# A change to a kernel

A Trainium2 kernel in raw Bass. Each change is traced through the code before it is run; then its result is given, and at the end why.

## The inputs

From the reference program:

~~~python
kernel_name = 'mk_dlrm_tower_d1_rec_r8_547c8e'
~~~

The reference program's inputs, by name, type and shape:

~~~text
r_bottom_output: float32 [512, 128]
ids: int32 [512, 26]
tbl_0: float32 [125000, 128]
tbl_1: float32 [1000, 128]
tbl_2: float32 [1000, 128]
tbl_3: float32 [12500, 128]
tbl_4: float32 [1000, 128]
tbl_5: float32 [12500, 128]
tbl_6: float32 [12500, 128]
tbl_7: float32 [12500, 128]
tbl_8: float32 [1250, 128]
tbl_9: float32 [12500, 128]
tbl_10: float32 [12500, 128]
tbl_11: float32 [12500, 128]
tbl_12: float32 [1250, 128]
tbl_13: float32 [1250, 128]
tbl_14: float32 [12500, 128]
tbl_15: float32 [1250, 128]
tbl_16: float32 [1000, 128]
tbl_17: float32 [1000, 128]
tbl_18: float32 [1000, 128]
tbl_19: float32 [1250, 128]
tbl_20: float32 [1000, 128]
tbl_21: float32 [1000, 128]
tbl_22: float32 [1250, 128]
tbl_23: float32 [1250, 128]
tbl_24: float32 [1000, 128]
tbl_25: float32 [1000, 128]
W_top1: float32 [479, 512]
b_top1: float32 [512]
W_top2: float32 [512, 256]
b_top2: float32 [256]
W_top3: float32 [256, 1]
~~~

## The kernel

This version passes the check below.

~~~python
from contextlib import ExitStack
import concourse.bass as bass
from concourse import mybir
F32 = mybir.dt.float32
F32R = mybir.dt.float32r
I32 = mybir.dt.int32
I16 = mybir.dt.int16
ALU = mybir.AluOpType
ACT = mybir.ActivationFunctionType
B = 512
D = 128
TABLES = 26
NF = TABLES + 1
LANES = 128
TILES = B // LANES
Q = 4
QP = 32
FP = 28
U = LANES // Q
LOOKED_UP = [1, 2, 4, 8, 16, 17, 18, 12, 20, 21, 24, 25]
LONG = [8, 12]
NL = len(LOOKED_UP)
GATHERED = [i for i in range(TABLES) if i not in LOOKED_UP]
NG = len(GATHERED)
SLOTS = [i + 1 for i in GATHERED + LOOKED_UP] + [0]
GROUP = 4
GROUPS = [range(a, min(a + GROUP, NG)) for a in range(0, NG, GROUP)]
TURNS = len(GROUPS)
FIRST_TILES = 3
KP = 125
KCS = (8, 10)
MAX_KC = max(KCS)
MAX_HALF = MAX_KC // 2
SPREAD = 112
DELTAS = NF // 2
ZG = 9
ZC = NF // ZG
ZK = ZG * DELTAS
H1, H2 = 512, 256
M1, M2 = H1 // 128, H2 // 128
UNIT = 16
UNITS = U // UNIT
BANKS = 2
GPS = 3
TOP = 3
LOOK = 4
WARM_UP = 3
WARM_ON = 2
OH_RING = 4
PARTS = 2
PART = B // PARTS
HL_RING = 2
LAST = TILES - 1
RAW_RING = 4
FIRST = 4
FAR_RING = 3
def group(t, g):
    slots = GROUPS[g]
    return range(slots[0], NG + 1) if g == TURNS - 1 and t >= FIRST_TILES else slots
def looked_up(j):
    return FIRST_TILES * LANES if j == 0 else B
def slot_of(j):
    return NG + j
def chunks(j):
    return KCS[1] if LOOKED_UP[j] in LONG else KCS[0]
def base_column(j):
    return 1 if LOOKED_UP[j] in LONG else 0
def work_order():
    order = []
    behind = {2: (0, 0), 3: (0, 1), 5: (0, 2), 6: (0, 3), 7: (1, 0), 8: (1, 1)}
    order += [("compare", 0, 0)]
    for j in range(NL - 2):
        order += [("compare", j + 1, 0), ("look", j, 0)]
        if j in behind:
            order.append(("turn", *behind[j]))
    order.append(("compare", NL - 1, 0))
    order += [("part", NL - 2, 0), ("part", NL - 2, 1), ("part", NL - 1, 0), ("part", NL - 1, 1), ("turn", 1, 2),
              ("bottom", 0, 0), ("turn", 1, 3), ("gram", 0), ("turn", 2, 0), ("part", NL - 2, 2), ("part", NL - 2, 3),
              ("part", NL - 1, 2), ("part", NL - 1, 3), ("pairs", 0), ("bottom", 0, 1), ("gram", 1), ("turn", 2, 1),
              ("l1", 0, 0), ("l1", 0, 1), ("turn", 2, 2), ("l1", 0, 2), ("l1", 0, 3), ("turn", 2, 3), ("pairs", 1),
              ("bottom", 1, 0), ("l2", 0), ("gram", 2), ("bottom", 1, 1), ("l1", 1, 0), ("l1", 1, 1), ("turn", 3, 0),
              ("l1", 1, 2), ("l1", 1, 3), ("pairs", 2), ("turn", 3, 1), ("l2", 1), ("bottom", 2, 0), ("bottom", 2, 1),
              ("l1", 2, 0), ("l1", 2, 1), ("turn", 3, 2), ("turn", 3, 3), ("bottom", 3, 0), ("gram", 3), ("l1", 2, 2),
              ("l1", 2, 3), ("l2", 2), ("pairs", 3), ("bottom", 3, 1), ("l1", 3, 0), ("l1", 3, 1), ("columns", 0),
              ("l1", 3, 2), ("l1", 3, 3), ("l2", 3, 0), ("l2", 3, 1), ("l3", 3)]
    order = [step if len(step) == 3 else (*step, 0) for step in order]
    return order
ORDER = work_order()
USES = [s for s in ORDER if s[0] in ("turn", "pairs", "l2", "columns", "l3")]
def bank(step, i, part=0):
    return USES.index((step, i, part)) % BANKS
def gram_bank(t, unit):
    return (UNITS * t + unit) % GPS
def top_bank(n):
    return GPS + (n + 1) % TOP
def look_bank(j):
    return (j - NL + 2) % LOOK
def spread_bank(j):
    return LOOK + j if j < 2 else look_bank(j)
def part_bank(j, samples):
    return look_bank(j) + 2 * samples
def paired(j):
    return j % 2 == 1
def by_act(j):
    return 0 < j < NL - 2 and (paired(j) or j >= FIRST)
def act_made(j):
    return sum(by_act(i) for i in range(j + 1))
def turn_count(t, g):
    return TURNS * t + g + 1
def tower(nc, bottom, ids, ids_t, ids_16, tables, w1, b1, w2, b2, b2_row, w3, w3_row, out):
    ctx = ExitStack()
    with ctx:
        def sb(name, shape, dt=F32):
            return ctx.enter_context(nc.sbuf_tensor(name, shape, dt))
        def sem(name):
            return ctx.enter_context(nc.semaphore(name))
        with (nc.sbuf_tensor("ids_b", [128, NL - FIRST, B], I16) as ids_b, nc.sbuf_tensor("far", [KP, FAR_RING, B], F32) as far,
              nc.sbuf_tensor("away", [KP, B], F32) as away, nc.sbuf_tensor("idt_h", [NL, B], I16) as idt_h,
              nc.sbuf_tensor("idt_i", [NL, B], I32) as idt_i, nc.sbuf_tensor("idt", [128, B], F32R) as idt,
              nc.sbuf_tensor("pick", [128, FIRST], F32R) as pick):
            pass
        gram = sb("gram", [128, 2, NF, U])
        pairs = sb("pairs", [128, NF - 1 + DELTAS, QP])
        zt = sb("zt", [ZK, 2, ZC, LANES])
        h1 = sb("h1", [128, 2, M1, LANES])
        h2 = sb("h2", [128, M2, LANES])
        biased = sb("biased", [128, H2])
        weighted = sb("weighted", [128, H2])
        z = sb("z", [128, NF * DELTAS])
        y = sb("y", [128, LAST])
        y_rows = sb("y_rows", [LAST, LANES])
        y_last = sb("y_last", [1, LANES])
        ids_sb = sb("ids_sb", [128, TILES * TABLES], I32)
        bot = sb("bot", [128, B])
        rows = sb("rows", [128, TILES, NG + 1, D])
        emb = sb("emb", [128, TILES, LANES, FP])
        raw = sb("raw", [KP, RAW_RING, MAX_KC * D])
        hi = sb("hi", [KP, HL_RING, MAX_KC * D], F32R)
        lo = sb("lo", [KP, HL_RING, MAX_KC * D], F32R)
        onehot = sb("onehot", [KP, OH_RING, MAX_HALF, B], F32R)
        row_i = sb("row_i", [KP, len(KCS)], I32)
        scrap = sb("scrap", [KP, 1])
        neg_row = sb("neg_row", [KP, len(KCS)])
        ident = sb("ident", [128, 128])
        w1z = sb("w1z", [ZK, ZC, H1])
        w1b = sb("w1b", [128, H1])
        w2_sb = sb("w2_sb", [128, M1, H2])
        w3_sb = sb("w3_sb", [128, M2])
        b1_sb = sb("b1_sb", [128, M1])
        b2_sb = sb("b2_sb", [128, M2])
        w3_rows = sb("w3_rows", [128, H2])
        b2_rows = sb("b2_rows", [128, H2])
        ring = ctx.enter_context(nc.psum_tensor("ring", [128, BANKS, 512], F32))
        acc = ctx.enter_context(nc.psum_tensor("acc", [128, GPS + TOP, 512], F32))
        ids_in = sem("ids_in")
        bot_in = sem("bot_in")
        w1z_in = sem("w1z_in")
        w2_in = sem("w2_in")
        w1b_in = sem("w1b_in")
        first_raw_in = sem("first_raw_in")
        raw_in = [sem(f"raw_in{k}") for k in range(RAW_RING)]
        rows_in = [[sem(f"rows_in{t}_{g}") for g in range(TURNS)] for t in range(TILES)]
        out_done = sem("out_done")
        ident_set = sem("ident_set")
        ones_set = sem("ones_set")
        row_set = sem("row_set")
        row_ready = sem("row_ready")
        hi_ready = sem("hi_ready")
        lo_ready = sem("lo_ready")
        idb_in = [sem(f"idb_in{k}") for k in range((NL - FIRST) // 2)]
        idt_in = sem("idt_in")
        idt_zero = sem("idt_zero")
        idt_ready = sem("idt_ready")
        idt_stored = sem("idt_stored")
        pick_ready = sem("pick_ready")
        first_ready = sem("first_ready")
        ids_spread = sem("ids_spread")
        far_ready = sem("far_ready")
        away_ready = sem("away_ready")
        oh_dve = sem("oh_dve")
        oh_first = sem("oh_first")
        oh_act = sem("oh_act")
        oh_late = sem("oh_late")
        oh_used = sem("oh_used")
        part_done = sem("part_done")
        emb_part = sem("emb_part")
        turned = sem("turned")
        emb_look = sem("emb_look")
        emb_bot = sem("emb_bot")
        emb_turned = sem("emb_turned")
        gram_done = sem("gram_done")
        cut_act = sem("cut_act")
        cut_dve = sem("cut_dve")
        pairs_ready = sem("pairs_ready")
        z_ready = sem("z_ready")
        pairs_done = sem("pairs_done")
        zt_ready = sem("zt_ready")
        l1_done = sem("l1_done")
        h1_ready = sem("h1_ready")
        l2_done = sem("l2_done")
        h2_act = sem("h2_act")
        h2_dve = sem("h2_dve")
        h2_biased = sem("h2_biased")
        y_ready = sem("y_ready")
        y_turned = sem("y_turned")
        y_copied = sem("y_copied")
        l3_done = sem("l3_done")
        y_last_ready = sem("y_last_ready")
        block = ctx.enter_context(nc.Block())
        @block.sync
        def _(sp):
            def load_rows(j, c0, c1, landed):
                table = tables[LOOKED_UP[j]].rearrange("(p k) d -> p (k d)", k=chunks(j))
                for p0, p1 in ((0, SPREAD), (SPREAD, KP)):
                    sp.dma_start(raw[p0:p1, j % RAW_RING, c0 * D:c1 * D],
                                 table[p0:p1, c0 * D:c1 * D]).then_inc(landed, 16)
            def load_ids(k):
                sp.dma_start(ids_b[:, 2 * k:2 * k + 2, :].rearrange("p j b -> p (j b)"),
                             ids_16[FIRST + 2 * k:FIRST + 2 * k + 2, :].rearrange("j b -> (j b)").unsqueeze(0)
                             .broadcast_to([128, 2 * B])).then_inc(idb_in[k], 16)
            sp.dma_start(idt_i[:], ids_t).then_inc(idt_in, 16)
            load_rows(0, 0, chunks(0) // 2, first_raw_in)
            load_rows(0, chunks(0) // 2, chunks(0), raw_in[0])
            load_rows(1, 0, chunks(1), raw_in[1])
            load_rows(2, 0, chunks(2), raw_in[2])
            load_rows(3, 0, chunks(3), raw_in[3])
            sp.wait_ge(idt_stored, 16)
            load_ids(0)
            for j in range(RAW_RING, NL):
                sp.wait_ge(lo_ready, 2 * (j - RAW_RING + 1))
                load_rows(j, 0, chunks(j), raw_in[j % RAW_RING])
                if j % 2 and (j - 3) // 2 < len(idb_in):
                    load_ids((j - 3) // 2)
                if j == NL // 2 - 2:
                    sp.dma_start(bot[:], bottom).then_inc(bot_in, 16)
            sp.wait_ge(oh_used, 2 * (NL - 4))
            sp.dma_start(w1b[:], w1[ZC * ZK:, :]).then_inc(w1b_in, 16)
            sp.dma_start(b1_sb[:], b1).then_inc(w1z_in, 16)
            sp.dma_start(b2_sb[:], b2).then_inc(w2_in, 16)
            sp.dma_start(w3_sb[:], w3).then_inc(w2_in, 16)
            sp.dma_start(b2_rows[:], b2_row.broadcast_to([128, H2])).then_inc(w2_in, 16)
            sp.dma_start(w3_rows[:], w3_row.broadcast_to([128, H2])).then_inc(w2_in, 16)
            sp.dma_start(w1z[:, 0, :], w1[0:ZK, :]).then_inc(w1z_in, 16)
            sp.wait_ge(oh_used, 2 * (NL - 3))
            for c in range(1, ZC):
                sp.dma_start(w1z[:, c, :], w1[c * ZK:(c + 1) * ZK, :]).then_inc(w1z_in, 16)
            sp.wait_ge(oh_used, 2 * (NL - 3) + 1)
            sp.dma_start(w2_sb[:], w2.rearrange("(c k) n -> k c n", c=M1)).then_inc(w2_in, 16)
            sp.wait_ge(y_copied, 1)
            sp.dma_start(out[0:LAST * LANES, :].rearrange("(t p) o -> t (p o)", p=LANES), y_rows[:]).then_inc(out_done, 16)
            sp.wait_ge(y_last_ready, 1)
            sp.dma_start(out[LAST * LANES:, :].rearrange("b o -> o b"), y_last[:]).then_inc(out_done, 16)
            sp.wait_ge(out_done, 16 * 2)
        @block.gpsimd
        def _(pool):
            for a, n in enumerate(KCS):
                nc.gpsimd.iota(row_i[:, a:a + 1], pattern=[[1, 1]], base=0, channel_multiplier=n).then_inc(row_set, 1)
            pool.wait_ge(ones_set, 1)
            nc.gpsimd.affine_select(out=ident[:], in_=ident[:], compare_op=ALU.is_equal, fill=0.0, base=0,
                                    pattern=[[-1, 128]], channel_multiplier=1).then_inc(ident_set, 1)
            pool.wait_ge(ids_in, 16)
            for t in range(TILES):
                for g in range(TURNS):
                    for slot in group(t, g):
                        table = (GATHERED + LOOKED_UP)[slot]
                        col = t * TABLES + table
                        nc.gpsimd.indirect_dma_start(
                            out=rows[:, t, slot, :], out_offset=None, in_=tables[table],
                            in_offset=bass.IndirectOffsetOnAxis(ap=ids_sb[:, col:col + 1], axis=0),
                        ).then_inc(rows_in[t][g], 16)
        @block.scalar
        def _(act):
            def split(j, half=0):
                if j >= HL_RING:
                    act.wait_ge(oh_used, 2 * (j - HL_RING + 1))
                if j == 0:
                    each = chunks(0) // 2 * D
                    act.wait_ge(raw_in[0] if half else first_raw_in, 32)
                    part = slice(half * each, (half + 1) * each)
                    nc.scalar.copy(hi[:, 0, part], raw[:, 0, part]).then_inc(hi_ready, 1)
                    return
                act.wait_ge(raw_in[j % RAW_RING], 32 * (j // RAW_RING + 1))
                nc.scalar.copy(hi[:, j % HL_RING, 0:chunks(j) * D], raw[:, j % RAW_RING, 0:chunks(j) * D]
                               ).then_inc(hi_ready, 2)
            def difference(j):
                if j < FIRST:
                    act.wait_ge(ids_spread, j + 1)
                    of = acc[0:KP, spread_bank(j), 0:looked_up(j)]
                else:
                    act.wait_ge(idb_in[(j - FIRST) // 2], 16)
                    of = ids_b[0:KP, j - FIRST, :]
                if j >= FAR_RING:
                    act.wait_ge(oh_dve, 2 * (j - FAR_RING + 1))
                c = base_column(j)
                nc.scalar.activation(far[:, j % FAR_RING, 0:looked_up(j)], of, ACT.Identity,
                                     bias=neg_row[:, c:c + 1]).then_inc(far_ready, 1)
            act.dma_start(ids_sb[:], ids).then_inc(ids_in, 16)
            act.wait_ge(row_ready, 1)
            nc.scalar.activation(scrap[:], neg_row[:, 0:1], ACT.Abs)
            for step, t, part in ORDER:
                if step == "compare":
                    if t == 0:
                        difference(0)
                        act.wait_ge(idt_ready, 1)
                        act.dma_start(ids_16, idt_h[:]).then_inc(idt_stored, 16)
                        split(0, 0)
                        difference(1)
                        split(0, 1)
                    elif t < HL_RING:
                        split(t)
                    if by_act(t):
                        if act_made(t) > 1:
                            act.wait_ge(oh_act, act_made(t) - 1)
                        act.wait_ge(far_ready, t + 1)
                        nc.scalar.activation(away[:], far[:, t % FAR_RING, :], ACT.Abs).then_inc(away_ready, 1)
                        act.wait_ge(away_ready, act_made(t))
                        n = 2 * t
                        if n >= OH_RING:
                            act.wait_ge(oh_used, n - OH_RING + 1)
                        nc.scalar.activation(onehot[:, n % OH_RING, 0, :], away[:], ACT.Relu,
                                             bias=1.0, scale=-1.0).then_inc(oh_act, 1)
                    if 0 < t < NL - 1:
                        difference(t + 1)
                elif step == "look":
                    if t + HL_RING < NL:
                        split(t + HL_RING)
                    if paired(t):
                        first, b = slot_of(t - 1), look_bank(t - 1)
                        act.wait_ge(oh_used, 2 * (t + 1))
                        tiles = FIRST_TILES if t == 1 else TILES
                        nc.scalar.copy(emb[:, 0:tiles, :, first:first + 2],
                                       acc[:, b:b + 2, 0:tiles * LANES].rearrange("d j (t p) -> d t p j", t=tiles)
                                       ).then_inc(emb_look, 1 if t == 1 else 2)
                        if t == 1:
                            nc.scalar.copy(emb[:, tiles:, :, first + 1],
                                           acc[:, b + 1, tiles * LANES:].rearrange("d (t p) -> d t p", p=LANES)
                                           ).then_inc(emb_look, 1)
                    if t == NL // 2:
                        act.wait_ge(bot_in, 16)
                        nc.scalar.copy(emb[:, :, :, NF - 1].rearrange("d t (u q) -> d t q u", q=Q),
                                       bot[:].rearrange("d (t q u) -> d t q u", t=TILES, q=Q)).then_inc(emb_bot, 1)
                elif step == "part":
                    samples, half = divmod(part, 2)
                    if (t, part) == (NL - 2, 1):
                        act.wait_ge(part_done, 1)
                        nc.scalar.copy(emb[:, 0:TILES // PARTS, :, slot_of(t)],
                                       acc[:, part_bank(t, 0), 0:PART].rearrange("d (t p) -> d t p", p=LANES)
                                       ).then_inc(emb_part, 1)
                    if (t, half) == (NL - 1, 1):
                        if samples == 0:
                            act.wait_ge(part_done, 2)
                            for i in range(TILES // PARTS):
                                nc.scalar.copy(emb[:, i, :, slot_of(t)],
                                               acc[:, part_bank(t, 0), i * LANES:(i + 1) * LANES]).then_inc(emb_part, 1)
                            continue
                        first, b = slot_of(NL - 2), part_bank(NL - 2, samples)
                        act.wait_ge(part_done, samples + 2)
                        nc.scalar.copy(emb[:, samples * TILES // PARTS:(samples + 1) * TILES // PARTS, :, first:first + 2],
                                       acc[:, b:b + 2, 0:PART].rearrange("d j (t p) -> d t p j", p=LANES)
                                       ).then_inc(emb_part, 1)
                elif step == "turn":
                    act.wait_ge(turned, turn_count(t, part))
                    b = bank(step, t, part)
                    slots = group(t, part)
                    n = len(slots)
                    nc.scalar.copy(emb[:, t, :, slots[0]:slots[0] + n],
                                   ring[:, b, 0:n * LANES].rearrange("d (p f) -> d p f", f=n)
                                   ).then_inc(emb_turned, 1)
                elif step == "gram":
                    if t >= 2:
                        act.wait_ge(pairs_ready, 2 * (t - 1))
                    act.wait_ge(gram_done, t * UNITS + 1)
                    nc.scalar.copy(gram[:, t % 2, :, 0:UNIT].rearrange("p g u -> p u g"),
                                   acc[:, gram_bank(t, 0), 0:UNIT * NF].rearrange("p (u g) -> p u g", g=NF)
                                   ).then_inc(cut_act, 1)
                elif step == "pairs":
                    if t >= 2:
                        act.wait_ge(l1_done, 2 * (t - 1))
                    act.wait_ge(pairs_done, t + 1)
                    b = bank(step, t)
                    nc.scalar.copy(zt[:, t % 2, :, :], ring[0:ZK, b, 0:ZC * LANES].rearrange("k (c p) -> k c p", c=ZC)
                                   ).then_inc(zt_ready, 1)
                elif step == "l1":
                    if t == 0:
                        act.wait_ge(w1z_in, 16 * (ZC + 1))
                    if t >= 2:
                        act.wait_ge(l2_done, t - 1)
                    half, m = divmod(part, M1 // 2)
                    if m == 0:
                        continue
                    act.wait_ge(l1_done, 2 * t + half + 1)
                    for n in range(M1 // 2):
                        m = M1 // 2 * half + n
                        nc.scalar.activation(h1[:, t % 2, m, :], acc[:, top_bank(2 * t + half), n * LANES:(n + 1) * LANES],
                                             ACT.Relu, bias=b1_sb[:, m:m + 1]).then_inc(h1_ready, 1)
                elif step == "l2" and (t, part) == (LAST, 0):
                    b = bank(step, t, part)
                    act.wait_ge(w2_in, 16 * 5)
                    act.wait_ge(l2_done, LAST + 1)
                    nc.scalar.activation(h2[:, 0, :], ring[:, b, 0:LANES], ACT.Relu,
                                         bias=b2_sb[:, 0:1]).then_inc(h2_act, 1)
                elif step == "columns":
                    act.wait_ge(y_turned, 1)
                    nc.scalar.copy(y_rows[:], ring[0:LAST, bank(step, t), 0:LANES]).then_inc(y_copied, 1)
                elif step == "l3":
                    act.wait_ge(l3_done, 1)
                    nc.scalar.copy(y_last[:], ring[0:1, bank(step, t), 0:LANES]).then_inc(y_last_ready, 1)
        @block.vector
        def _(dve):
            nc.vector.memset(ident[:], 1.0).then_inc(ones_set, 1)
            nc.vector.memset(idt[:].bitcast(F32), 0.0).then_inc(idt_zero, 1)
            dve.wait_ge(row_set, len(KCS))
            nc.vector.tensor_scalar(neg_row[:], row_i[:], -1.0, None, ALU.mult).then_inc(row_ready, 1)
            dve.wait_ge(ident_set, 1)
            nc.vector.tensor_copy(pick[:], ident[:, 0:FIRST]).then_inc(pick_ready, 1)
            dve.wait_ge(idt_in, 16)
            dve.wait_ge(idt_zero, 1)
            nc.vector.tensor_copy(idt[0:NL, :], idt_i[:]).then_inc(first_ready, 1)
            nc.vector.tensor_copy(idt_h[:], idt_i[:]).then_inc(idt_ready, 1)
            def rest(t, half):
                start, end = half * chunks(t) // 2 * D, (half + 1) * chunks(t) // 2 * D
                dve.wait_ge(hi_ready, 2 * t + half + 1)
                if t >= HL_RING:
                    dve.wait_ge(oh_used, 2 * (t - HL_RING + 1))
                nc.vector.tensor_tensor(lo[:, t % HL_RING, start:end], raw[:, t % RAW_RING, start:end],
                                        hi[:, t % HL_RING, start:end].bitcast(F32),
                                        ALU.subtract).then_inc(lo_ready, 1)
            for step, t, part in ORDER:
                if step == "compare":
                    dve.wait_ge(far_ready, t + 1)
                    for half in range(2):
                        n = 2 * t + half
                        if n >= OH_RING:
                            dve.wait_ge(oh_used, n - OH_RING + 1)
                        for k in range(1 if by_act(t) and half == 0 else 0, chunks(t) // 2):
                            c = half * chunks(t) // 2 + k
                            of = slice(0, looked_up(t) if t < NL - 2 else PART)
                            ins = nc.vector.tensor_scalar(onehot[:, n % OH_RING, k, of], far[:, t % FAR_RING, of], float(c),
                                                          None, ALU.is_equal)
                            if n == 0 and k < chunks(t) // 2 - 1:
                                ins.then_inc(oh_first, 1)
                        ins.then_inc(oh_dve, 1)
                        rest(t, half)
                    if t == NL - 1:
                        for n in range(2 * (NL - 2), 2 * NL):
                            j, half = divmod(n, 2)
                            for k in range(chunks(j) // 2):
                                c = half * chunks(j) // 2 + k
                                ins = nc.vector.tensor_scalar(onehot[:, n % OH_RING, k, PART:], far[:, j % FAR_RING, PART:],
                                                              float(c), None, ALU.is_equal)
                            ins.then_inc(oh_late, 1)
                elif step == "gram":
                    if t >= 2:
                        dve.wait_ge(pairs_ready, 2 * (t - 1))
                    dve.wait_ge(gram_done, t * UNITS + 2)
                    nc.vector.tensor_copy(gram[:, t % 2, :, UNIT:2 * UNIT].rearrange("p g u -> p u g"),
                                          acc[:, gram_bank(t, 1), 0:UNIT * NF].rearrange("p (u g) -> p u g", g=NF)
                                          ).then_inc(cut_dve, 1)
                    dve.wait_ge(cut_dve, t + 1)
                    dve.wait_ge(cut_act, t + 1)
                    if t:
                        dve.wait_ge(z_ready, t)
                    nc.vector.transpose(pairs[:, 0:NF - 1, :], gram[:, t % 2, 1:NF, :]).then_inc(pairs_ready, 1)
                    nc.vector.transpose(pairs[:, NF - 1:, :], gram[:, t % 2, 0:DELTAS, :]).then_inc(pairs_ready, 1)
                    dve.wait_ge(pairs_ready, 2 * (t + 1))
                    if t:
                        dve.wait_ge(pairs_done, t)
                    start = pairs[:, 0, 0:1]
                    picked = bass.AP(start.tensor, start.offset, [list(start.ap[0]), [QP + 1, NF], [QP, DELTAS]])
                    nc.vector.tensor_copy(z[:].rearrange("p (g e) -> p g e", g=NF), picked).then_inc(z_ready, 1)
                elif step == "l2" and t < LAST:
                    if t == 0:
                        dve.wait_ge(w2_in, 16 * 5)
                    if t:
                        dve.wait_ge(y_ready, t)
                    dve.wait_ge(l2_done, t + 1)
                    nc.vector.tensor_tensor(biased[:], ring[:, bank(step, t), 0:H2], b2_rows[:],
                                            ALU.add).then_inc(h2_biased, 1)
                    dve.wait_ge(h2_biased, t + 1)
                    nc.vector.scalar_tensor_tensor(weighted[:], biased[:], 0.0, w3_rows[:], ALU.max, ALU.mult,
                                                   accum_out=y[:, t:t + 1]).then_inc(y_ready, 1)
                elif step == "l2" and part == 1:
                    dve.wait_ge(l2_done, LAST + 2)
                    nc.vector.tensor_scalar(h2[:, 1, :], ring[:, bank(step, t, 1), 0:LANES],
                                            b2_sb[:, 1:2], 0.0, ALU.add, ALU.max).then_inc(h2_dve, 1)
        @block.tensor
        def _(pe):
            def wait_emptied(step, t, part=0):
                n = USES.index((step, t, part))
                if n < BANKS:
                    return
                was, i, g = USES[n - BANKS]
                if was == "turn":
                    pe.wait_ge(emb_turned, turn_count(i, g))
                elif was == "pairs":
                    pe.wait_ge(zt_ready, i + 1)
                elif was == "l2" and i < LAST:
                    pe.wait_ge(h2_biased, i + 1)
                elif was == "l2":
                    pe.wait_ge(h2_dve if g else h2_act, 1)
                elif was == "columns":
                    pe.wait_ge(y_copied, 1)
            def warm(count):
                for n in range(count):
                    nc.tensor.matmul(acc[:, look_bank(0), 0:LANES], ident[:], ident[:], start=True, stop=True)
            pe.wait_ge(ident_set, 1)
            warm(WARM_UP)
            for step, t, part in ORDER:
                b = bank(step, t, part) if step in ("turn", "pairs", "l2", "columns", "l3") else None
                if step == "compare":
                    if t > 0:
                        continue
                    pe.wait_ge(pick_ready, 1)
                    pe.wait_ge(first_ready, 1)
                    for n in range(FIRST):
                        nc.tensor.matmul(acc[:, spread_bank(n), 0:looked_up(n)], pick[:, n:n + 1].broadcast_to([128, 128]),
                                         idt[:, 0:looked_up(n)], start=True, stop=True).then_inc(ids_spread, 1)
                    warm(WARM_ON)
                elif step == "look":
                    if t >= LOOK:
                        pe.wait_ge(emb_look, (t - LOOK) // 2 * 2 + 2)
                    for half in range(2):
                        n = 2 * t + half
                        if n > 0:
                            pe.wait_ge(oh_dve, n + 1)
                        pe.wait_ge(hi_ready, n + 1)
                        for part_of in (hi, lo):
                            if part_of is lo:
                                pe.wait_ge(lo_ready, n + 1)
                            each = chunks(t) // 2
                            for i in range(each):
                                if n == 0 and part_of is hi:
                                    if i < each - 1:
                                        pe.wait_ge(oh_first, i + 1)
                                    else:
                                        pe.wait_ge(oh_dve, 1)
                                k = (i + 1) % each if half == 0 and by_act(t) else i
                                c = each * half + k
                                if part_of is hi and c == 0 and by_act(t):
                                    pe.wait_ge(oh_act, act_made(t))
                                mm = nc.tensor.matmul(acc[:, look_bank(t), 0:looked_up(t)], part_of[:, t % HL_RING, c * D:(c + 1) * D],
                                                      onehot[:, n % OH_RING, k, 0:looked_up(t)],
                                                      start=(half == 0 and i == 0 and part_of is hi),
                                                      stop=(half == 1 and i == each - 1 and part_of is lo))
                        mm.then_inc(oh_used, 1)
                elif step == "part":
                    samples, half = divmod(part, 2)
                    b = part_bank(t, samples)
                    if half == 0:
                        pe.wait_ge(emb_look, NL - 4 + 2 * samples)
                    n = 2 * t + half
                    if samples == 0:
                        pe.wait_ge(oh_dve, n + 1)
                        pe.wait_ge(hi_ready, n + 1)
                    else:
                        pe.wait_ge(oh_late, n - 2 * (NL - 2) + 1)
                    each = chunks(t) // 2
                    for part_of in (hi, lo):
                        if samples == 0 and part_of is lo:
                            pe.wait_ge(lo_ready, n + 1)
                        for i in range(each):
                            k = (i + 1) % each if half == 0 and by_act(t) else i
                            c = each * half + k
                            if samples == 0 and part_of is hi and c == 0 and by_act(t):
                                pe.wait_ge(oh_act, act_made(t))
                            mm = nc.tensor.matmul(acc[:, b, 0:PART], part_of[:, t % HL_RING, c * D:(c + 1) * D],
                                                  onehot[:, n % OH_RING, k, samples * PART:(samples + 1) * PART],
                                                  start=(half == 0 and i == 0 and part_of is hi),
                                                  stop=(half == 1 and i == each - 1 and part_of is lo))
                    if (t, half) == (NL - 1, 1) or (t, part) == (NL - 2, 1):
                        mm.then_inc(part_done, 1)
                elif step == "turn":
                    wait_emptied(step, t, part)
                    slots = group(t, part)
                    pe.wait_ge(rows_in[t][part], 16 * len(slots))
                    turn = ring[:, b, 0:len(slots) * LANES].rearrange("d (p f) -> d p f", f=len(slots))
                    for n, slot in enumerate(slots):
                        mm = nc.tensor.transpose(turn[:, :, n], rows[:, t, slot, :],
                                                 ident[:])
                    mm.then_inc(turned, 1)
                elif step == "gram":
                    if t == 0:
                        pe.wait_ge(emb_bot, 1)
                    pe.wait_ge(emb_part, t + 2 if t < TILES // PARTS else 4)
                    pe.wait_ge(emb_turned, turn_count(t, TURNS - 1))
                    for k in range(U):
                        unit, at = divmod(k, UNIT)
                        n = UNITS * t + unit
                        if n == 1 and at == 0:
                            pe.wait_ge(emb_part, 3)
                        if n == GPS - 1 and at == 0:
                            pe.wait_ge(emb_part, 4)
                        if n >= GPS and at == 0:
                            i, half = divmod(n - GPS, UNITS)
                            pe.wait_ge(cut_dve if half else cut_act, i + 1)
                        for q in range(Q):
                            one = emb[:, t, Q * k + q, 0:NF]
                            mm = nc.tensor.matmul(acc[QP * q:QP * q + NF, gram_bank(t, unit), at * NF:(at + 1) * NF],
                                                  one, one, start=True, stop=True)
                        if at == UNIT - 1:
                            mm.then_inc(gram_done, 1)
                elif step == "pairs":
                    wait_emptied(step, t)
                    pe.wait_ge(z_ready, t + 1)
                    for c in range(ZC):
                        mm = nc.tensor.transpose(ring[0:ZK, b, c * LANES:(c + 1) * LANES],
                                                 z[:, c * ZK:(c + 1) * ZK], ident[:])
                    mm.then_inc(pairs_done, 1)
                elif step == "bottom":
                    n = 2 * t + part
                    if n == 0:
                        pe.wait_ge(w1b_in, 16)
                    if n == 2:
                        pe.wait_ge(emb_part, 4)
                    if n >= TOP:
                        pe.wait_ge(h1_ready, M1 // 2 * (n - TOP + 1))
                    for m in range(M1 // 2):
                        c = M1 // 2 * part + m
                        nc.tensor.matmul(acc[:, top_bank(n), m * LANES:(m + 1) * LANES], w1b[:, c * 128:(c + 1) * 128],
                                         bot[:, t * LANES:(t + 1) * LANES], start=(m == 0), stop=False)
                elif step == "l1":
                    half, m = divmod(part, M1 // 2)
                    if part == 0:
                        pe.wait_ge(zt_ready, t + 1)
                    if t == 0 and part == 0:
                        pe.wait_ge(w1z_in, 16 * (ZC + 1))
                    for c in range(ZC):
                        mm = nc.tensor.matmul(acc[:, top_bank(2 * t + half), m * LANES:(m + 1) * LANES],
                                              w1z[:, c, part * 128:(part + 1) * 128], zt[:, t % 2, c, :],
                                              start=False, stop=(m == M1 // 2 - 1 and c == ZC - 1))
                    if part % 2:
                        mm.then_inc(l1_done, 1)
                elif step == "l2" and t < LAST:
                    wait_emptied(step, t)
                    if t == 0:
                        pe.wait_ge(w2_in, 16 * 5)
                    for k in range(M1):
                        pe.wait_ge(h1_ready, M1 * t + k + 1)
                        mm = nc.tensor.matmul(ring[:, b, 0:H2], h1[:, t % 2, k, :], w2_sb[:, k, :], start=(k == 0),
                                              stop=(k == M1 - 1))
                    mm.then_inc(l2_done, 1)
                elif step == "l2":
                    if part == 0:
                        wait_emptied(step, t, 0)
                        wait_emptied(step, t, 1)
                        turns = [(0, 0), (1, 0), (0, 1), (1, 1), (2, 0), (3, 0)]
                    else:
                        turns = [(2, 1), (3, 1)]
                    for k, m in turns:
                        if m == 0:
                            pe.wait_ge(h1_ready, M1 * t + k + 1)
                        mm = nc.tensor.matmul(ring[:, bank(step, t, m), 0:LANES], w2_sb[:, k, m * 128:(m + 1) * 128],
                                              h1[:, t % 2, k, :], start=(k == 0), stop=(k == M1 - 1))
                    mm.then_inc(l2_done, 1)
                elif step == "columns":
                    wait_emptied(step, t)
                    pe.wait_ge(y_ready, LAST)
                    nc.tensor.transpose(ring[0:LAST, b, 0:LANES], y[:], ident[:]).then_inc(y_turned, 1)
                elif step == "l3":
                    wait_emptied(step, t)
                    for k in range(M2):
                        pe.wait_ge(h2_dve if k else h2_act, 1)
                        mm = nc.tensor.matmul(ring[0:1, b, 0:LANES], w3_sb[:, k:k + 1], h2[:, k, :],
                                              start=(k == 0), stop=(k == M2 - 1))
                    mm.then_inc(l3_done, 1)
def pair_rows():
    rows = []
    for g in range(NF):
        for delta in range(1, DELTAS + 1):
            i, j = sorted((SLOTS[g], SLOTS[(g + delta) % NF]))
            rows.append(i * (2 * NF - i - 1) // 2 + j - i - 1)
    return rows
def kernel(**inputs):
    import numpy as np
    import concourse.bacc as bacc
    from concourse.bass_utils import run_bass_kernel_spmd
    nc = bacc.Bacc("TRN2", target_bir_lowering=False, num_devices=1)
    arrays = {}
    def given(name, array):
        array = np.ascontiguousarray(array)
        arrays[name] = array
        return nc.dram_tensor(name, array.shape, mybir.dt.from_np(array.dtype), kind="ExternalInput").ap()
    w1 = np.asarray(inputs["W_top1"])
    order = pair_rows() + list(range(NF * DELTAS, w1.shape[0]))
    ids = np.asarray(inputs["ids"]).reshape(TILES, Q, U, TABLES).transpose(0, 2, 1, 3).reshape(TILES, LANES, TABLES)
    bottom_d = given("bottom_t", np.asarray(inputs["r_bottom_output"]).T)
    ids_d = given("ids", ids.transpose(1, 0, 2).reshape(LANES, TILES * TABLES))
    ids_t_d = given("ids_t", ids.reshape(B, TABLES).T[LOOKED_UP])
    ids_16_d = nc.dram_tensor("ids_16", (NL, B), I16, kind="Internal").ap()
    tables_d = [given(f"tbl_{i}", inputs[f"tbl_{i}"]) for i in range(TABLES)]
    w1_d = given("w1", w1[order])
    b1_d = given("b1", np.asarray(inputs["b_top1"]).reshape(M1, 128).T)
    w2_d = given("w2", inputs["W_top2"])
    b2_d = given("b2", np.asarray(inputs["b_top2"]).reshape(M2, 128).T)
    b2_row_d = given("b2_row", np.asarray(inputs["b_top2"]).reshape(1, H2))
    w3_row_d = given("w3_row", np.asarray(inputs["W_top3"]).reshape(1, H2))
    w3_d = given("w3", np.asarray(inputs["W_top3"]).reshape(M2, 128).T)
    out_d = nc.dram_tensor("out", (B, 1), F32, kind="ExternalOutput").ap()
    tower(nc, bottom_d, ids_d, ids_t_d, ids_16_d, tables_d, w1_d, b1_d, w2_d, b2_d, b2_row_d, w3_d, w3_row_d, out_d)
    return run_bass_kernel_spmd(nc, [arrays], core_ids=[0]).results[0]["out"]
~~~

## The check

Each version is built for the chip and then run in the instruction-level simulator with its race detector on. The run must end, and the outputs must be finite and agree with the reference within bounds. A version can fail by a data race, a semaphore race, a deadlock, NaN or inf, wrong values, a read of memory that it has not written, or a refusal by the build. The simulator fills memory that was never written with NaN and refuses most reads of bytes that still belong to an earlier tile. The race detector takes semaphore waits and drains, with what follows from them, as order. Queue order serves between TensorE's matmuls and transposes, except in the row-tile case below; on another engine it does not order a compute instruction's write after an earlier compute instruction's read, whatever the distance. It also counts as data races, when nothing orders them, two engines on one PSUM bank and 32-partition quadrant, reads included; two matmuls from different row tiles of one tiling mode into one bank and quadrant; and two Pool instructions in which different Q7 cores both read or both write the same 16 partitions, the cores being counted from each operand's start partition. A wait on an engine's compute instruction covers its earlier compute instructions. Most reads of SBUF or PSUM bytes last written under another tensor's name are refused, padding included.

## Change 1, to the kernel above

~~~diff
--- before.py
+++ after.py
@@ -41,8 +41,8 @@
 UNIT = 16
 UNITS = U // UNIT
 BANKS = 2
-GPS = 3
-TOP = 3
+GPS = 2
+TOP = 4
 LOOK = 4
 WARM_UP = 3
 WARM_ON = 2
@@ -89,10 +89,8 @@
 USES = [s for s in ORDER if s[0] in ("turn", "pairs", "l2", "columns", "l3")]
 def bank(step, i, part=0):
     return USES.index((step, i, part)) % BANKS
-def gram_bank(t, unit):
-    return (UNITS * t + unit) % GPS
 def top_bank(n):
-    return GPS + (n + 1) % TOP
+    return GPS + (n + 2) % TOP
 def look_bank(j):
     return (j - NL + 2) % LOOK
 def spread_bank(j):
@@ -119,7 +117,6 @@
               nc.sbuf_tensor("idt_i", [NL, B], I32) as idt_i, nc.sbuf_tensor("idt", [128, B], F32R) as idt,
               nc.sbuf_tensor("pick", [128, FIRST], F32R) as pick):
             pass
-        gram = sb("gram", [128, 2, NF, U])
         pairs = sb("pairs", [128, NF - 1 + DELTAS, QP])
         zt = sb("zt", [ZK, 2, ZC, LANES])
         h1 = sb("h1", [128, 2, M1, LANES])
@@ -189,8 +186,6 @@
         emb_bot = sem("emb_bot")
         emb_turned = sem("emb_turned")
         gram_done = sem("gram_done")
-        cut_act = sem("cut_act")
-        cut_dve = sem("cut_dve")
         pairs_ready = sem("pairs_ready")
         z_ready = sem("z_ready")
         pairs_done = sem("pairs_done")
@@ -366,13 +361,6 @@
                     nc.scalar.copy(emb[:, t, :, slots[0]:slots[0] + n],
                                    ring[:, b, 0:n * LANES].rearrange("d (p f) -> d p f", f=n)
                                    ).then_inc(emb_turned, 1)
-                elif step == "gram":
-                    if t >= 2:
-                        act.wait_ge(pairs_ready, 2 * (t - 1))
-                    act.wait_ge(gram_done, t * UNITS + 1)
-                    nc.scalar.copy(gram[:, t % 2, :, 0:UNIT].rearrange("p g u -> p u g"),
-                                   acc[:, gram_bank(t, 0), 0:UNIT * NF].rearrange("p (u g) -> p u g", g=NF)
-                                   ).then_inc(cut_act, 1)
                 elif step == "pairs":
                     if t >= 2:
                         act.wait_ge(l1_done, 2 * (t - 1))
@@ -450,18 +438,14 @@
                                                               float(c), None, ALU.is_equal)
                             ins.then_inc(oh_late, 1)
                 elif step == "gram":
-                    if t >= 2:
-                        dve.wait_ge(pairs_ready, 2 * (t - 1))
-                    dve.wait_ge(gram_done, t * UNITS + 2)
-                    nc.vector.tensor_copy(gram[:, t % 2, :, UNIT:2 * UNIT].rearrange("p g u -> p u g"),
-                                          acc[:, gram_bank(t, 1), 0:UNIT * NF].rearrange("p (u g) -> p u g", g=NF)
-                                          ).then_inc(cut_dve, 1)
-                    dve.wait_ge(cut_dve, t + 1)
-                    dve.wait_ge(cut_act, t + 1)
                     if t:
                         dve.wait_ge(z_ready, t)
-                    nc.vector.transpose(pairs[:, 0:NF - 1, :], gram[:, t % 2, 1:NF, :]).then_inc(pairs_ready, 1)
-                    nc.vector.transpose(pairs[:, NF - 1:, :], gram[:, t % 2, 0:DELTAS, :]).then_inc(pairs_ready, 1)
+                    dve.wait_ge(gram_done, UNITS * (t + 1))
+                    grams = acc[:, 0:UNITS, 0:UNIT * NF].rearrange("p n (u g) -> p g n u", g=NF)
+                    nc.vector.transpose(pairs[:, 0:NF - 1, :].rearrange("p g (n u) -> p g n u", n=UNITS),
+                                        grams[:, 1:NF]).then_inc(pairs_ready, 1)
+                    nc.vector.transpose(pairs[:, NF - 1:, :].rearrange("p g (n u) -> p g n u", n=UNITS),
+                                        grams[:, 0:DELTAS]).then_inc(pairs_ready, 1)
                     dve.wait_ge(pairs_ready, 2 * (t + 1))
                     if t:
                         dve.wait_ge(pairs_done, t)
@@ -585,17 +569,13 @@
                     pe.wait_ge(emb_turned, turn_count(t, TURNS - 1))
                     for k in range(U):
                         unit, at = divmod(k, UNIT)
-                        n = UNITS * t + unit
-                        if n == 1 and at == 0:
+                        if t == 0 and k == UNIT:
                             pe.wait_ge(emb_part, 3)
-                        if n == GPS - 1 and at == 0:
-                            pe.wait_ge(emb_part, 4)
-                        if n >= GPS and at == 0:
-                            i, half = divmod(n - GPS, UNITS)
-                            pe.wait_ge(cut_dve if half else cut_act, i + 1)
+                        if t and k == 0:
+                            pe.wait_ge(pairs_ready, 2 * t)
                         for q in range(Q):
                             one = emb[:, t, Q * k + q, 0:NF]
-                            mm = nc.tensor.matmul(acc[QP * q:QP * q + NF, gram_bank(t, unit), at * NF:(at + 1) * NF],
+                            mm = nc.tensor.matmul(acc[QP * q:QP * q + NF, unit, at * NF:(at + 1) * NF],
                                                   one, one, start=True, stop=True)
                         if at == UNIT - 1:
                             mm.then_inc(gram_done, 1)
~~~

### Trace

1. Hunks in order.
 - GPS 3→2, TOP 3→4: `acc` keeps 6 banks.
 - `gram_bank` is dropped; `top_bank` becomes 2+(n+2)%4.
 - The SBUF tensor `gram` [128,2,27,32] is removed from the allocation list.
 - Semaphores `cut_act` and `cut_dve` are removed.
 - The ScalarE gram copy goes, with its waits on `pairs_ready` and `gram_done`.
 - The VectorE copy goes. The two transposes read `acc` banks 0 and 1 directly as a [g,2,16] view.
 - TensorE writes grams to banks 0/1, with waits `emb_part` 3 and `pairs_ready` 2*t.

2. Gram banks on TensorE.
 - `part_bank` gives (10,0)→0, (11,0)→1, (10,1)→2, (11,1)→3.
 - At t=0, unit 0 uses bank 0. Its last reader is the ScalarE copy that raises `emb_part` to 1, and the code waits for 2.
 - Unit 1 uses bank 1, read by the copies that raise `emb_part` to 2 and 3. `if t == 0 and k == UNIT` waits for 3.
 - At t=1, `emb_part` 3 and `emb_turned` 8 cover the operands and `pairs_ready` 2 covers both transposes of t=0. At t=3 the wait is 6, both transposes of t=2.
 - The banks are handed over properly.

3. Top banks: n=0→4, 1→5, 2→2, 3→3, 4→4, 5→5, 6→2, 7→3.
 - n=2 waits `emb_part` 4, which ends the ScalarE read of banks 2 and 3 together, so n=3 is covered too.
 - n=4 waits `h1_ready` 2 (reads of n=0), and n=7 waits 8 (reads of n=3). Both counts come from l1 steps earlier in ORDER.
 - No bank conflict appears, and these waits form no cycle.

4. VectorE transposes.
 - `gram_done` 2(t+1) covers both units.
 - Source strides are g 1, n 512, u 27; the destination is [32,26],[16,2],[1,16]. That is three free dims, fp32, one PSUM input and SBUF output.
 - Stream order has 32 elements per g, k=16n+u, as the old `gram` had. The Trainium skill gives 32×32 blocks but does not say how a builder checks an innermost run of 16.
 - Partitions 27..31 of each quadrant hold earlier look and part results under the same name `acc`. They land in columns 27..31 of `pairs`, and `picked` tops out at 26*33+12*32=1242, row 38 column 26, so it never reads them.
 - `z_ready` t guards rewriting `pairs`. `pairs_ready` 2(t+1) guards the pick, and `pairs_done` guards z.

5. Waits removed with the ScalarE gram block: did another step lean on them? "pairs" has its own `pairs_done` wait, the turns have `turned`, and l1 has `l1_done`. None depended on the removed ones.

6. Removed allocation: does `gram` matter to the layout? The first `with (...)` opens seven tensors and closes with `pass`, so their bytes are handed to the tensors allocated afterwards. Temporaries per partition:
 - ids_b 8*512*2=8192, range 0–8192
 - far 6144, to 14336
 - away 2048, to 16384
 - idt_h 1024, to 17408
 - idt_i 2048, to 19456
 - idt 2048, to 21504
 - pick 16, to 21520

7. Is this reuse real?
 - Permanent tensors before the change: gram 6912, pairs 4992, zt 3072, h1 4096, h2 1024, biased 1024, weighted 1024 (end 22144), z 1404, y 12, y_rows 512, y_last 512, ids_sb 416, bot 2048 (about 27048).
 - Then rows 30720, emb 57344, raw 20480, hi and lo 20480, onehot 40960, and about 14900 of weights, ident and small ones, for about 211932 bytes.
 - About 208 KiB (212992) is usable. Adding 21520 for separate temporaries would not fit, so the passing kernel must overlay them.
 - Before the change all temporaries ended (21520) inside `weighted` (22144). Every overlaid tensor was written late.

8. The layout after the change: pairs 0–4992, zt 8064, h1 12160, h2 13184, biased 14208, weighted 15232, z 16636, y 16648, y_rows 17160, y_last 17672, ids_sb 17672–18088, bot to 20136, rows from 20136. Rounding each up to 32 bytes shifts `ids_sb` to about 17696–18112, the same picture. `ids_sb` now lies inside `idt_i` (17408–19456) on partitions 0..11, `bot` overlaps `idt_i` and `idt`, and `rows` at t=0 overlaps `idt` and `pick`.

9. Are the accesses ordered?
 - SP starts with `sp.dma_start(idt_i[:], ids_t).then_inc(idt_in, 16)`.
 - ScalarE starts with `act.dma_start(ids_sb[:], ids).then_inc(ids_in, 16)`.
 - Neither engine waits before its DMA, and the Trainium skill states that DMAs from different issuing engines are unordered except by completion semaphores.
 - Both write partitions 0..11 of the shared bytes, so this is a write-write race on every schedule. VectorE's `tensor_copy(idt[0:NL, :], idt_i[:])` waits only `idt_in` and `idt_zero`, so it also races the `ids_sb` DMA.

10. Next, the gathers. Pool waits `ids_in` 16 and issues into `rows[:, 0, 0, :]` at 20136. VectorE's `memset(idt...)` and TensorE's spread matmuls reading `idt` and `pick` have no wait tying them to those gathers. This is a second data race. `bot` is loaded only at j=4, after `lo_ready` counts, so it is less pressing.

11. Weighing. The semaphore and bank rework holds; the builder's view of the 16-long runs is the only other doubt. The shifted SBUF overlay puts `ids_sb` over `idt_i`, written by the first two unordered DMAs of the run. A stale-name read of either could be reported too, but the unordered writes come before any such read. The forecast is a data race, met at the start.

Verdict before the run: it fails with a data race (chance of passing: 5 in 100).

### Result

The version failed with a data race.

~~~text
RaceCondition: Single-core race (core 0)
WRITE(ids_sb) without proper synchronization with prior op WRITE(idt_i) that updates idt_in to 16, but this WRITE only waited on idt_in >= 0. Both are SDMA packets (numbered per (queue, engine) ring, over the whole run, in the order their producers registered them): prior is packets on HWDGE queue of SP (qSPDynamicHW) engines 0,1,2,3,4,5,6,7,8,9,10,11 (#0 on engine 0); current is packets on HWDGE queue of Activation (qActDynamicHW) engines 0,1,2,3,4,5,6,7,8,9,10,11,12,13,14,15 (#0 on engine 0): different DMA queues, and nothing but a waited semaphore orders packets across queues. Remedy: wait  [cut]
Prior Instruction I-52 :  SP DMACopy out=[dt.int32@idt_i_set:[[512, 12], [1, 512]]] in=[dt.int32@ids_t_set:[[512, 12], [1, 512]]] queue=qSPDynamicHW mode=Copy oob_is_err=True cce_op=AluOpType.bypass single_packet=False ant_dge_precooked=True  update:S[idt_in]+=16
Current Instruction I-291 : ACT DMACopy out=[dt.int32@ids_sb_set:[[104, 128], [1, 104]]] in=[dt.int32@ids_set:[[104, 128], [1, 104]]] queue=qActDynamicHW mode=Copy oob_is_err=True cce_op=AluOpType.bypass single_packet=False ant_dge_precooked=True  update:S[ids_in]+=16
~~~

## Trying a fix

Steps 8 and 9 found it: without `gram`, `ids_sb` starts near 17672 inside `idt_i`, so I-52 on SP and I-291 on Activation collide, with only `idt_in` >= 0 waited. The remedy is cut. Moving late-loaded `w2_sb` ahead also clears `rows` and `bot` from `idt` and `pick`.

~~~diff
--- before.py
+++ after.py
@@ -128,4 +128,5 @@
         y_rows = sb("y_rows", [LAST, LANES])
         y_last = sb("y_last", [1, LANES])
+        w2_sb = sb("w2_sb", [128, M1, H2])
         ids_sb = sb("ids_sb", [128, TILES * TABLES], I32)
         bot = sb("bot", [128, B])
@@ -142,5 +143,4 @@
         w1z = sb("w1z", [ZK, ZC, H1])
         w1b = sb("w1b", [128, H1])
-        w2_sb = sb("w2_sb", [128, M1, H2])
         w3_sb = sb("w3_sb", [128, M2])
         b1_sb = sb("b1_sb", [128, M1])
~~~

The 4096 bytes of `w2_sb` move `ids_sb` to at least 21768, past `pick` at 21520, and add no space. The `w2_sb` load waits for `oh_used` 19, after the TensorE reads of `idt` and `pick` and the VectorE reads of `idt_i`. `z` over `away` and `idt_h` is ordered through `emb_part`, `gram_done` and `pairs_ready`. The remaining risk is whether the builder and simulator take the transposes' innermost runs of 16. Chance of passing: 70 in 100.

The patched version passed the check.

The pass confirms that moving `w2_sb` cures the overlap by placement, with no wait added, and it settles for the check the forecast's doubt about runs of 16; the patched version was not run on a chip. Nothing of the change is given up. The margin past `pick` is 248 bytes in the unpadded sum. `z` over `idt_h` also leans on `idt_stored`, since a DMA reads `idt_h`.

## Why change 1 failed

The deciding rule is that only a waited semaphore orders DMAs of two queues, which the Trainium skill's page on DMA bandwidth and descriptors states too. The same two DMAs stand in the passing kernel, where `gram` kept `ids_sb` past 21520, at 24584 by the unpadded sum.

A chip could be harmed (not run): if `idt_i` lands last, gather indices are wrong. If `ids_sb` lands after `idt_i` but before VectorE's copies, the compared ids are wrong.

The trace in hindsight. The forecast before the run was right. Step 9, resting on the layout of steps 6 to 8, decided it and named the reported pair. One wording there is false: the copy into `idt` "waits only `idt_in` and `idt_zero`". VectorE has also passed `row_set` and `ident_set` by then; neither follows from `ids_in`, so that race stands. The packed placement was an assumption about the allocator; the message confirms the overlap, not the offsets. The second fault, gathers into `rows` over `idt` and `pick`, was not reported; in the patched version `rows` starts at 24232 by the same sum, past 21520.

To carry over. When a change removes or shrinks an SBUF tensor allocated after a closed `with` group, recompute every later offset, and check each tensor that now falls on the freed bytes for any write that no semaphore orders with the temporaries' use.
